# A change to a kernel

A Trainium2 kernel in raw Bass. Each change is traced through the code before it is run; then its result is given, and at the end why.

## The inputs

The reference program's inputs, by name, type and shape:

~~~text
L0_attn_x: float32 [4, 2048, 256]
L0_attn_qkv_w: float32 [256, 768]
L0_attn_qkv_b: float32 [768]
L0_attn_out_w: float32 [256, 256]
L0_attn_out_b: float32 [256]
L0_ffn_gate_w: float32 [16, 256]
L0_ffn_gate_bias: float32 [16]
L0_ffn_w1: float32 [16, 192, 256]
L0_ffn_w2: float32 [16, 256, 192]
L0_ffn_w3: float32 [16, 192, 256]
L0_ffn_ws1: float32 [192, 256]
L0_ffn_ws2: float32 [256, 192]
L0_ffn_ws3: float32 [192, 256]
L0_c: float32 [4, 256]
L0_wmod: float32 [256, 1536]
~~~

## The kernel

This version passes the check below. Parts that the changes do not touch are left out, as marked.

~~~python
from contextlib import ExitStack
import numpy as np
import concourse.bass as bass
from concourse import mybir
F32 = mybir.dt.float32
I32 = mybir.dt.int32
U32 = mybir.dt.uint32
BF16 = mybir.dt.bfloat16
ALU = mybir.AluOpType
ACT = mybir.ActivationFunctionType
AX = mybir.AxisListType
B, T, D, H, HD = 4, 2048, 256, 16, 16
N = B * T
NT = N // 128
E, I, G = 16, 192, 4
IH = I // 2
NE = E + 1
TOPK = 4
PARTS = 2
FIRST = (0, 32)
TILES = (32, 32)
MT = max(TILES)
NI = tuple(n * TOPK + E - 1 for n in TILES)
BIG = 1e30
EPS = 1e-5
XT, PT_, NP, XI, XS, YG, RB, XQ = 3, 3, 5, 5, 6, 3, 8, 6
OWN = 5
STEPS = [(c, kt) for c in range(4) for kt in range(4 * c + 4)]
W_PARTS = ((0, 3), (3, 6), (6, 9), (9, 12), (12, 15), (15, NE))
ROUTE_SLOTS = 167
LOADS = [(z, 64 * odd + row, odd, k, n) for odd in (0, 1)
         for z, row, k, n in ((0, 0, 0, 2), (0, 32, 0, 2), (1, 0, 0, 1), (1, 16, 0, 1), (1, 32, 1, 1), (1, 48, 1, 1))]
LOADS += [(z, 64 - 64 * odd + row, odd, k, 1) for odd in (0, 1) for z, row, k in ((0, 0, 2), (0, 16, 0), (1, 0, 0), (1, 16, 2))]
NL = len(LOADS)
class Arena:
    def __init__(self, nc, at, end=None):
        self.nc, self.at, self.end = nc, at, end
    def __call__(self, name, shape, dt):
        size = (int(np.prod(shape[1:])) * (2 if dt == BF16 else 4) + 31) // 32 * 32
        assert self.end is None or self.at + size <= self.end, name
        t = self.nc.alloc_sbuf_tensor_at(name, shape, dt, offset=self.at)
        self.at += size
        return t
class Sems(dict):
    def __init__(self, nc, ctx):
        self.nc, self.ctx = nc, ctx
    def __missing__(self, name):
        self[name] = self.ctx.enter_context(self.nc.semaphore(name))
        return self[name]
class Once:
    def __init__(self, eng):
        self.eng, self.seen = eng, {}
    def wait_ge(self, sem, value):
        if self.seen.get(sem.num, 0) < value:
            self.eng.wait_ge(sem, value)
            self.seen[sem.num] = value
class Order:
    def __init__(self):
        self.items, self.nth = [], {}
    def __call__(self, name, *at):
        seen = self.nth.setdefault(name, {})
        seen[at] = len(seen) + 1
        self.items.append((name, *at))
    def n(self, name, *at):
        return self.nth[name][at]
    def has(self, name, *at):
        return at in self.nth.get(name, {})
class Units:
    def __init__(self):
        self.count, self.names, self.bank, self.before = 0, [], {}, {}
        self.banks = [1, 7]
    def __call__(self, *item):
        n = len(self.banks)
        self.bank[item] = self.banks[self.count % n]
        self.before[item] = self.names[self.count - n] if self.count >= n else None
        self.names.append(item)
        self.count += 1
def max_items(g):
    for j in (0, 2):
        for t in range(16):
            for kc in range(t // 4 + 1):
                yield ("max", g, j, t, kc)
                yield ("max", g, j + 1, t, kc)
        for k in (j, j + 1):
            yield ("neg", g, k)
            yield ("nturn", g, k)
def plan():
# ... lines 88 to 90 left out
    def unit(name, *at):
        if name in ("max", "nturn", "o_proj", "o_turn", "o_logits", "cnt"):
            u(name, *at)
        o(name, *at)
# ... lines 95 to 122 left out
    def fill(c):
        nonlocal filled
        if c >= 8:
            filled += 1
            while len(early) > total - total * filled // 96:
                unit(*early.pop(0))
# ... lines 129 to 153 left out
    o("lo", 15)
    while early:
        unit(*early.pop(0))
    o("attend")
    u.banks = [4, 5, 6]
    late = []
    def tick():
        for x in list(late):
            x[0] -= 1
            if x[0] <= 0:
                late.remove(x)
                for item in x[1]:
                    o(*item)
    def project(b):
        stages = ("o_load", "o_proj", "o_x1", "o_stat", "o_h2", "o_turn", "o_logits")
        for it in range(16 + len(stages) - 1):
            for d in reversed(range(len(stages))):
                if 0 <= it - d < 16:
                    while stages[d] == "o_proj" and not o.has("on", b, 3, (it - d) // 4):
                        yield
                    unit(stages[d], b, it - d)
                    yield
    def route(p):
        o("route0", p)
        while not o.has("o_logits", (FIRST[p] + TILES[p] - 1) // 16, 15):
            yield
        o("sge", p)
        for k in range(ROUTE_SLOTS):
            if k in (81, 82):
                unit("cnt", p, k - 81)
            o("route", p, k)
            yield
    def scatter(p):
        o("zero", p)
        yield
        o("hs", p, 0)
        o("hs", p, 1)
        for z in range(E):
            o("zpad", p, z)
            yield
        for t in range(TILES[p]):
            for j in range(TOPK):
                o("scat", p, t, j)
                yield
            if t + 2 < TILES[p]:
                o("hs", p, t + 2)
    def chain(*gens):
        for f in gens:
            yield from f
    def drain(f):
        for _ in f:
            pass
    def pumped(pumps):
        for x in pumps:
            x[1] += x[2]
            while x[1] >= 1:
                x[1] -= 1
                next(x[0], None)
    pend = []
    def values(g, i):
        c, kt = STEPS[i]
        o("pv", g, i)
        if kt == 4 * c + 3:
            o("oc", g // 4, g % 4, c)
            late.append([6, [("inv", g // 4, g % 4, c)]])
            late.append([10, [("on", g // 4, g % 4, c)]])
    part0 = chain(route(0), scatter(0))
    proj = [project(b) for b in range(4)]
    for part in range(NL):
        o("loadg", 1, part)
    for g in range(16):
        pumps = []
        if g % 4 == 0 and g > 0:
            pumps.append([proj[g // 4 - 1], 0.0, 4])
        if g % 4 == 3:
            pumps.append([proj[g // 4], -8.0, 2])
        if g >= 8:
            pumps.append([part0, 0.0, 0.7 if g == 12 else 1.7 if g > 12 else 1.4])
        mu = list(max_items(g + 1)) if g < 15 else []
        done = 0
        first = 11 if g == 0 else 0
        for i in range(40):
            want = min(len(mu), -(-len(mu) * max(0, i + 1 - first) // (38 - first)))
            def maxima(upto):
                nonlocal done
                while done < upto:
                    unit(*mu[done])
                    done += 1
            maxima((done + want) // 4 * 2)
            for j in range(4):
                o("st", g, i, j)
                if j % 2:
                    o("exp", g, i, j // 2)
            maxima(want)
            if len(pend) == 2:
                values(*pend.pop(0))
            pend.append((g, i))
            if i >= 2:
                pumped(pumps)
            tick()
            part = (i - 12 if g == 0 else i - 4)
            if g < 14 and 0 <= part < NL:
                o("loadg", g + 2, part)
            if i == 8 and g < 15:
                o("loadv", g + 1)
            if g == 15 and 9 <= i < 27 and i % 3 == 0:
                o("w13", (i - 9) // 3)
        if g % 4 == 0 and g > 0:
            drain(proj[g // 4 - 1])
    drain(part0)
    for n in range(2):
        o("jload", n)
    while pend:
        values(*pend.pop(0))
    o("w2")
    u.banks = [7]
    while late:
        tick()
    o("experts")
    def collect(p):
        o("yg", p, 0)
        o("yg", p, 1)
        for t in range(TILES[p]):
            if t + 2 < TILES[p]:
                o("yg", p, t + 2)
            yield
            while p > 0 and not o.has("fin", t):
                yield
            for j in range(TOPK):
                if j:
                    yield
                o("comb", p, t, j)
    jobs = [("x", 0, i) for i in range(NI[0])]
    jobs += [("x", 1, i) for i in range(NI[1])]
    jobs += [("s", i // 32, i) for i in range(NT)]
    def run(n0, n1, *pumps):
        pumps = [[f, 0.0, rate] for f, rate in pumps]
        for n in range(n0, min(n0 + XQ - 1, n1)):
            if not o.has("jload", n):
                o("jload", n)
        for m in range(n0, n1 + 3):
            for n in range(max(n0, m - 3), min(m, n1 - 1) + 1):
                if m - n == 0:
                    o("jin", n)
                    if jobs[n][0] == "s":
                        o("xload", n)
                    if n + XQ - 1 < n1:
                        o("jload", n + XQ - 1)
                elif m - n == 1:
                    o("jgate", n)
                elif m - n == 2:
                    o("jturn", n)
                else:
                    o("jdown", n)
                    if jobs[n][0] == "s":
                        o("fin", jobs[n][2])
            pumped(pumps)
        for f in pumps:
            drain(f[0])
    run(0, NI[0], (chain(proj[3], route(1), scatter(1)), 2.65))
    o("second")
    run(NI[0], sum(NI), (collect(0), 1))
    run(sum(NI), len(jobs), (collect(1), 2.3))
    return o, u, jobs
def program(nc, x, wqk, wv, bqk, bv, wo, ob, gw, gbias, w13, w2, cT, wmod, ropec, ropes, consts, fconst, out):
    def scratch(name, shape, dt=F32):
        return nc.dram_tensor(name, shape, dt, kind="Internal").ap()
    parts_d = scratch("qk_parts", [B, H, 2, 3, HD, T], BF16)
    v_d = scratch("v_rows", [B, 4, 128, T // 128, 68])
    x1_d = scratch("x1_rows", [N, D])
    h2_d = scratch("h2_rows", [N, D])
    mod_d = scratch("mod_rows", [4, B, D])
    rd_d = scratch("rden_rows", [64, 4, 512])
    xg_d = [scratch(f"x_slots{p}", [(NI[p] + 1 + E) * 128, D]) for p in range(PARTS)]
    y_d = [scratch(f"y_slots{p}", [NI[p] * 128, D]) for p in range(PARTS)]
    o, u, jobs = plan()
    with ExitStack() as ctx:
        s = Sems(nc, ctx)
        PB = ctx.enter_context(nc.psum_tensor("PB", [128, 8, 512], F32))
        A = Arena(nc, (int(nc.sbuf_base) + 31) // 32 * 32)
        ident = A("ident", [128, 128], F32)
        pick = A("pick", [128, 2, 128], BF16)
        tri = A("tri", [128, 2, 128], BF16)
        mhalf = A("mhalf", [128, 4], F32)
        mT = A("mT", [128, 4, 4], F32)
        obB = A("obB", [128, 256], F32)
        wo_s = A("wo_s", [128, 4, 256], F32)
        mx = A("mx", [128, 4, 16, 4], F32)
        nm = A("nm", [128, 4, 16], F32)
        nh = A("nh", [16, 2, 2, 128], BF16)
        nh_end = A.at
        L = A("L", [128, NT, 16], F32)
        sidu = A("sidu", [128, NT, 4], U32)
        wts = A("wts", [128, NT, 4], F32)
        tile_es = A("tile_es", [33, NI[0] + 1], I32)
        tile_e = [tile_es[32 * p:32 * p + 1, :] for p in range(PARTS)]
        gw_s = A("gw_s", [128, 2, 16], F32)
        gbB = A("gbB", [128, 16], F32)
        FC = MT + NI[0] + 1 + 1 + 2 * E
# ... lines 353 to 366 left out
        rsf = A("rsf", [128, 2], F32)
        Rsg, Rsb, Rrk, Rcm, Rsa = (A(f"R{n}", [128, MT, 16], F32) for n in ("sg", "sb", "rk", "cm", "sa"))
        Rselb = A("Rselb", [128, MT, 16], BF16)
        Rwsum = A("Rwsum", [128, MT], F32)
# ... lines 371 to 376 left out
        ON = A("ON", [128, 4, T], F32)
        qo_at = A.at
        QO = A("QO", [128, 3, 4, T], BF16)
        ko_at = A.at
        KO = A("KO", [128, 3, 4, T], BF16)
        v_at = A.at
        V = A("V", [128, 2, 16, 68], F32)
        P = A("P", [128, NP, 2, 512], F32)
# ... lines 385 to 388 left out
        def A_(name, shape, dt, pools=pools):
            size = (int(np.prod(shape[1:])) * (2 if dt == BF16 else 4) + 31) // 32 * 32
            pool = next(p for p in [*pools, *late_pools] if p.at + size <= p.end)
            return pool(name, shape, dt)
        pt = [A_(f"pt{w}", [128, 3, 4, 512], BF16, late_pools) for w in range(PT_)]
        vst = A_("vst", [128, 2, 4, 4, 68], F32, late_pools)
# ... lines 395 to 427 left out
        A.at = qo_at + w_end
        W2 = [A("W20", [IH, NE, 256], F32)]
        GB = A("GB", [128, 4, 256], F32)
        assert A.at <= ko_at
        A.at = ko_at + w_end + 5 * 256 * 4
        W2.append(A("W21", [IH, NE, 256], F32))
        assert A.at <= v_at
        A.at = v_at
# ... lines 436 to 443 left out
        A.at = on_at
# ... lines 445 to 449 left out
        xch = x.rearrange("(c t p) d -> c p t d", t=4, p=128)
        def nb(step):
            c, kt = STEPS[step]
            q0 = max(c * 512, kt * 128)
            return (c + 1) * 512 - q0, q0 - c * 512
        def diag(step):
            return STEPS[step][1] >= 4 * STEPS[step][0]
        def chunk(g, i):
            return 4 * g + STEPS[i][0]
        def pbuf(g, i, p):
            return (2 * (40 * g + i) + p) % NP
        def pbuf_before(g, i, p):
            k = 2 * (40 * g + i) + p - NP
            return None if k < 0 else (k // 2 // 40, k // 2 % 40)
        def cut(g, i, p):
            return o.n("cut", g, i, p)
# ... lines 466 to 537 left out
        def last_with(count, key):
            return count[key]
        freed = {}
        for item, before in u.before.items():
# ... lines 542 to 560 left out
        def max_n(g, j):
            return o.n("max", g, j, 15, 3)
        pv_last = {g: o.n("pv", g, 39) for g in range(16)}
        n_logits = o.nth["o_logits"]
        def t_x1(i):
            return s[f"w_x1{i % XI}"], rows_done["w_x1", i]
        def t_h2(i):
            return s[f"w_h2{i % 3}"], rows_done["w_h2", i]
        y_bank = {n: 6 if n < NI[0] or (n - NI[0]) % 2 == 0 else 7 for n in range(len(jobs))}
        y_free = {n: n if n <= NI[0] else n - 1 for n in range(1, len(jobs))}
        block = ctx.enter_context(nc.Block())
        @block.sync
        def _(sync):
# ... lines 574 to 576 left out
            def load_x(c):
                sync.dma_start(xt[:, c % XT], xch[c]).then_inc(s[f"l_x{c % XT}"], 16)
            def load_xi(b, t):
                i = 16 * b + t
                sync.dma_start(xin[:, i % XI], x[128 * i:128 * i + 128, :]).then_inc(s[f"l_xi{i % XI}"], 16)
            for name, *at in o.items:
# ... lines 583 to 616 left out
                elif name == "loadg":
                    g, part = at
                    b, h0, k3 = g // 4, 4 * (g % 4), (g + 2) % 3
                    if g == 0:
                        for c in (1, 2, 3):
                            q.wait_ge(s[f"w_p{c % PT_}"], w_done[c])
                    elif g > 2:
                        q.wait_ge(s["pv"], pv_last[g - 3])
                    z, row, odd, k, n = LOADS[part]
                    sync.dma_start((QO, KO)[z][row:row + 16 * n, k3, odd:4:2, :],
                                   parts_d[b, h0 + odd:h0 + 4:2, z, k:k + n].rearrange("h k d t -> (k d) h t")
                                   ).then_inc(s[f"l_g{k3}"], 16)
                elif name == "loadv":
                    (g,) = at
                    if g == 0:
                        q.wait_ge(s["w_v0"], 32)
                        q.wait_ge(s["w_v1"], 32)
                    elif g > 1:
                        q.wait_ge(s["pv"], pv_last[g - 2])
                    sync.dma_start(V[:, g % 2], v_d[g // 4, g % 4]).then_inc(s[f"l_v{g % 2}"], 16)
                elif name == "attend":
                    for w in range(PT_):
                        q.wait_ge(s[f"w_p{w}"], n_w[w])
                    for k in (0, 1):
                        q.wait_ge(s[f"w_v{k}"], 8 * 16)
                    q.wait_ge(s["w_mod"], 16)
                    for j in range(4):
                        q.wait_ge(s[f"w_nm{j}"], 32)
                    q.wait_ge(s["nl"], 4)
                    q.wait_ge(s["hT"], 32)
                    q.wait_ge(s["obB"], 1)
                    q.wait_ge(s["l_o"], 48)
                    q.wait_ge(s["l_v0"], 16)
                    q.wait_ge(s["vb"], 32)
                    for k in (0, 1):
                        sync.dma_start(KO[96:98, k, 0:4:2, :], KO[96:98, 2, 0:4:2, :]).then_inc(s["l_ones"], 16)
                        sync.dma_start(KO[32:64, k, 1:4:2, :], KO[32:64, 2, 1:4:2, :]).then_inc(s["l_ones"], 16)
                        sync.dma_start(QO[34:64, k, 1:4:2, :], QO[34:64, 2, 1:4:2, :]).then_inc(s["l_ones"], 16)
                    sync.dma_start(gw_s[:, :, :], gw.rearrange("(k p) n -> p k n", p=128)).then_inc(s["l_rt"], 16)
                    sync.dma_start(fc_s[:, :], fconst).then_inc(s["l_rt"], 16)
                    sync.dma_start(gbB[:, :], gbias.partition_broadcast(128)).then_inc(s["l_rt"], 16)
                elif name == "oc":
                    b, gi, c = at
                    k, n = (4 * (4 * b + gi) + c) % 2, 4 * (4 * b + gi) + c
                    q.wait_ge(s["oc"], n + 1)
                    if n >= 2:
                        q.wait_ge(s["rd"], n - 1)
                    sync.dma_start(d16[:, k, :], osb[16:113:32, k, :].rearrange("p (a f) -> p a f", f=16)).then_inc(s[f"l_d{k}"], 16)
                elif name == "inv":
                    b, gi, c = at
                    n = 4 * (4 * b + gi) + c
                    k = n % 2
                    q.wait_ge(s["rd"], n + 1)
                    sync.dma_start(rd_d[n].rearrange("j (a f) -> (j a) f", f=16), r16[:, k, :]).then_inc(s[f"w_rd{k}"], 16)
                    q.wait_ge(s[f"w_rd{k}"], 16 * (n // 2 + 1))
                    if n >= 2:
                        q.wait_ge(s["on"], n - 1)
                    for j in range(4):
                        sync.dma_start(rden[32 * j:32 * j + 32, k, :], rd_d[n, j].partition_broadcast(32)).then_inc(s[f"l_rd{k}"], 16)
                elif name == "o_load":
                    b, t = at
                    i = 16 * b + t
                    if t == 0:
                        if b:
                            q.wait_ge(s["xg"], 16 * b)
                            q.wait_ge(s["h2"], 16 * b)
                        sync.dma_start(gaB[:, :], mod_d[0, b].partition_broadcast(128)).then_inc(s["l_ga"], 16)
                        sync.dma_start(modB[:, :, :], mod_d[2:4, b].partition_broadcast(128)).then_inc(s["l_mb"], 16)
                    if i >= XI:
                        q.wait_ge(s["xn2"], i - XI + 1)
                        q.wait_ge(*t_x1(i - XI))
# ... lines 688 to 698 left out
                elif name == "zero":
                    (p,) = at
                    q.wait_ge(s["zr"], p + 1)
                    for z in range(TILES[p] * TOPK, NI[p] + 1):
                        sync.dma_start(xg_d[p][128 * z:128 * z + 128, :], zr).then_inc(s[f"w_t{p}"], 16)
                elif name == "hs":
# ... lines 705 to 716 left out
                elif name == "jload":
                    (n,) = at
                    kind, p, i = jobs[n]
                    q.wait_ge(s["pv"], pv_last[14 if n < 3 else 15])
                    if n >= XQ:
                        q.wait_ge(s["jt"], n - XQ + 1)
                    if kind == "s":
                        q.wait_ge(*t_h2(i))
                        sync.dma_start(xq[n % XQ], h2_d[128 * i:128 * i + 128, :]).then_inc(s[f"l_q{n % XQ}"], 16)
                    else:
                        for k in range(3):
                            q.wait_ge(s[f"w_s{p}{k}"], s_last[p, k])
                        sync.dma_start(xq[n % XQ], xg_d[p][128 * i:128 * i + 128, :]).then_inc(s[f"l_q{n % XQ}"], 16)
                elif name == "xload":
                    (n,) = at
                    kind, p, i = jobs[n]
                    if n - XS >= sum(NI):
                        q.wait_ge(s["fin"], o.n("fin", jobs[n - XS][2]))
                    q.wait_ge(s["pv"], pv_last[15])
# ... lines 736 to 743 left out
                elif name == "fin":
                    (i,) = at
                    n = sum(NI) + i
                    q.wait_ge(s["fin"], o.n("fin", i))
                    sync.dma_start(out[128 * i:128 * i + 128, :], yo[:, n % 2]).then_inc(y_last[n][0], 16)
# ... lines 749 to 754 left out
        def _(pe):
# ... lines 756 to 758 left out
            def expert(n):
                kind, p, i = jobs[n]
                if kind != "x":
                    return slice(E, E + 1)
                if (p, i) not in regs:
                    k = min(RB, NI[p] + 1 - i)
                    half = i // RB % 2 * RB
                    pe.load(pe_regs[half:half + k], tile_e[p][:, i:i + k])
                    for j in range(k):
                        regs[p, i + j] = pe.snap(pe_regs[half + j], min_val=0, max_val=E)
                return bass.ds(regs[p, i], 1)
            for name, *at in o.items:
                item = (name, *at)
                if name == "mod":
                    q.wait_ge(s["l_wm"], 16)
                    q.wait_ge(s["c_v"], 3)
                    for n, (kind, f) in enumerate([(k, f) for k in (0, 1) for f in (0, 1)]):
                        for k in (0, 1):
                            col = kind * 256 + f * 128
                            mm = pe.matmul(PB[:, 7, 4 * n:4 * n + 4], wm_s[:, k, col:col + 128], sc[:, k, :], start=k == 0, stop=k == 1)
                    mm.then_inc(s["m_mod"], 1)
                elif name == "turn":
# ... lines 781 to 785 left out
                    for i in range(4):
                        mm = pe.transpose(PB[:, 0, 128 * i:128 * i + 128], xn[:, c % 2, i, 128 * f:128 * f + 128], ident[:, :])
                    mm.then_inc(s["tp"], 1)
                elif name == "gates":
                    for n, kind in enumerate((2, 5, 3, 4)):
                        for k in (0, 1):
                            mm = pe.matmul(PB[0:4, 1 + 5 * (n // 2), 256 * (n % 2):256 * (n % 2) + 256], sc[:, k, :],
                                           wm_s[:, k, kind * 256:kind * 256 + 256], start=k == 0, stop=k == 1)
                    mm.then_inc(s["m_gate"], 1)
# ... lines 795 to 797 left out
                    for gi in range(4):
                        mm = pe.matmul(PB[:, 7, 256:512], bvB[:, gi, :], wo_s[:, gi, :], start=gi == 0, stop=gi == 3)
                    mm.then_inc(s["m_bv"], 1)
                elif name == "qk":
                    c, m, f = at
                    if f == 0:
                        q.wait_ge(s["hT"], 2 * c + 2)
                        q.wait_ge(s["l_w"], 80)
                        if c:
                            q.wait_ge(s["rot"], 4 * (c - 1) + 2 * (m // 2) + 2)
                    mm = pe.matmul(PB[:, 2 + m, :], wqk_s[:, f, 128 * m:128 * m + 128], hT[:, c % 2, f, :], start=f == 0, stop=f == 1)
                    if f == 1:
                        mm.then_inc(s["qk"], 1)
                elif name == "v":
                    c, i = at
                    if i % 2 == 0:
                        if 2 * c + i // 2:
                            q.wait_ge(s["vb"], 2 * c + i // 2)
                        else:
                            q.wait_ge(s["gate"], 8)
                    for f in (0, 1):
                        mm = pe.matmul(PB[:, 6, 256 * (i % 2):256 * (i % 2) + 256], hT[:, c % 2, f, 128 * i:128 * i + 128],
                                       wv_s[:, f, :], start=f == 0, stop=f == 1)
                    if i % 2:
                        mm.then_inc(s["v"], 1)
                elif name == "attend":
                    q.wait_ge(s["rot"], 64)
                    q.wait_ge(s["vb"], 32)
                    q.wait_ge(s["hT"], 32)
                    q.wait_ge(s["nl"], 4)
                    q.wait_ge(s["mx"], max_n(0, 3))
                    q.wait_ge(s["p0"], 1)
                elif name == "max":
                    g, j, t, kc = at
                    k3, n = (g + 2) % 3, min(512, 128 * (t + 1) - 512 * kc)
                    bank = u.bank[item]
                    q.wait_ge(s[f"l_g{k3}"], 16 * NL * (g // 3 + 1))
                    if item in freed:
                        q.wait_ge(*freed[item])
                    half = slice(64 * (j % 2), 64 * (j % 2) + 64)
                    mm = pe.matmul(PB[:, bank, 0:n], QO[half, k3, j, 128 * t:128 * t + 128], KO[half, k3, j, 512 * kc:512 * kc + n],
                                   start=True, stop=True)
                    if kc == t // 4:
                        pe.matmul(PB[:, bank, n - 128:n], pick[half, 0, :], tri[half, 0, :], start=False, stop=True, skip_group_check=True)
                        mm = pe.matmul(PB[:, bank, n - 64:n], pick[half, 1, :], tri[half, 1, 64:128], start=False, stop=True,
                                       skip_group_check=True)
                    mm.then_inc(s["max"], 1)
                elif name == "nturn":
                    g, j = at
                    q.wait_ge(s["nm"], o.n("neg", g, j))
                    q.wait_ge(*freed[item])
                    pe.transpose(PB[0:16, u.bank[item], 0:128], nm[:, j, :], ident[:, :]).then_inc(s["nturn"], 1)
                elif name == "st":
                    g, i, j = at
                    c, kt = STEPS[i]
                    k3, p = (g + 2) % 3, j // 2
                    n, c0 = nb(i)
                    q0 = 512 * c + c0
                    q.wait_ge(s[f"l_g{k3}"], 16 * NL * (g // 3 + 1))
                    q.wait_ge(s[f"w_nm{j}"], 32 * (g + 1))
                    if g:
                        q.wait_ge(s["l_ones"], 96)
                    if o.n("exp", g, i, p) > 2:
                        q.wait_ge(s["exp"], o.n("exp", g, i, p) - 2)
                    rows = slice(0, 128 if j % 2 else 98)
                    mm = pe.matmul(PB[:, j, 0:n], KO[rows, k3, j, 128 * kt:128 * kt + 128], QO[rows, k3, j, q0:q0 + n],
                                   start=True, stop=True)
                    if j % 2:
                        mm.then_inc(s["st"], 1)
                elif name == "pv":
                    g, i = at
                    c, kt = STEPS[i]
                    n, c0 = nb(i)
                    for p in (0, 1):
                        if diag(i):
                            q.wait_ge(s["cut"], cut(g, i, p))
                        else:
                            q.wait_ge(s["exp"], o.n("exp", g, i, p))
                    q.wait_ge(s[f"l_v{g % 2}"], 16 * (g // 2 + 1))
                    if kt == 0:
                        if chunk(g, i):
                            q.wait_ge(s["oc"], chunk(g, i))
                        q.wait_ge(s["p0"], 1)
                    for j in range(4):
                        mm = pe.matmul(PB[32 * j:32 * j + 17, 7, c0:512], V[:, g % 2, kt, 17 * j:17 * j + 17],
                                       P[:, pbuf(g, i, j // 2), j % 2, 0:n], start=kt == 0, stop=True, skip_group_check=True)
                    mm.then_inc(s["pv"], 1)
                elif name == "o_proj":
                    b, t = at
                    bank = u.bank[item]
                    q.wait_ge(s["on"], o.n("on", b, 3, t // 4))
                    if u.bank[item] == 7:
                        q.wait_ge(s["oc"], 64)
                    if item in freed:
                        q.wait_ge(*freed[item])
                    for gi in range(4):
                        mm = pe.matmul(PB[:, bank, 0:256], ON[:, gi, 128 * t:128 * t + 128], wo_s[:, gi, :], start=gi == 0, stop=gi == 3)
                    mm.then_inc(s["proj"], 1)
                elif name == "o_turn":
                    b, t = at
                    i, bank = 16 * b + t, u.bank[item]
                    q.wait_ge(s["h2"], i + 1)
# ... lines 900 to 902 left out
                    for f in (0, 1):
                        mm = pe.transpose(PB[:, bank, 128 * f:128 * f + 128], h2t[:, i % 3, 128 * f:128 * f + 128], ident[:, :])
                    mm.then_inc(s["o_turn"], 1)
                elif name == "o_logits":
# ... lines 907 to 913 left out
                    for f in (0, 1):
                        mm = pe.matmul(PB[:, bank, 0:16], lT[:, f, :], gw_s[:, f, :], start=f == 0, stop=f == 1)
                    mm.then_inc(s["logits"], 1)
                elif name == "cnt":
# ... lines 918 to 920 left out
                    q.wait_ge(*freed[item])
                    pe.matmul(PB[:, u.bank[item], 0:512], (onesb, utri)[m][:, :], Rselb[:, :, :].rearrange("p t e -> p (t e)"),
                              start=True, stop=True).then_inc(s["cnt"], 1)
                elif name == "jin":
                    (n,) = at
                    k = n % 2
                    q.wait_ge(s[f"l_q{n % XQ}"], 16 * (n // XQ + 1))
                    if n >= 2:
                        q.wait_ge(s["xT"], n - 1)
                    else:
                        q.wait_ge(s["exp"], 1280)
                    for f in (0, 1):
                        mm = pe.transpose(PB[:, k, 128 * f:128 * f + 128], xq[n % XQ][:, 128 * f:128 * f + 128], ident[:, :])
                    mm.then_inc(s["jt"], 1)
                elif name == "jgate":
# ... lines 936 to 942 left out
                    for f in (0, 1):
                        mm = pe.matmul(PB[:, 2 + k, 0:2 * I], xT[:, k, f, :], W13[f][:, expert(n), :], start=f == 0, stop=f == 1)
                    mm.then_inc(s["gu"], 1)
                elif name == "jturn":
# ... lines 947 to 949 left out
                    if n >= 2:
                        q.wait_ge(s["haT"], n - 1)
                    else:
                        q.wait_ge(s["mx"], o.n("max", 15, 3, 15, 3))
                        q.wait_ge(s["nl"], 64)
                        q.wait_ge(s["cnt_v"], 2)
                    for f in (0, 1):
                        mm = pe.transpose(PB[0:IH, 4 + k, 128 * f:128 * f + 128], ha[:, k, IH * f:IH * f + IH], ident[:, :])
                    mm.then_inc(s["ht"], 1)
                elif name == "jdown":
# ... lines 960 to 973 left out
        def _(dve):
# ... lines 975 to 993 left out
            step = [0]
            def route(p):
                T0, PT = FIRST[p], TILES[p]
                sg, sb, rk, cm, sa, selb = (t[:, 0:PT, :] for t in (Rsg, Rsb, Rrk, Rcm, Rsa, Rselb))
# ... lines 998 to 1004 left out
                def prev():
                    if step[0]:
                        q.wait_ge(s["rt"], step[0])
                def done(ins):
                    step[0] += 1
                    ins.then_inc(s["rt"], 1)
                def tt(out, a, b, op):
                    prev()
                    done(dve.tensor_tensor(out, a, b, op))
                def ts(out, a, s1, s2, op0, op1=None):
                    prev()
                    if op1 is None:
                        done(dve.tensor_scalar(out, a, s1, s2, op0))
                    else:
                        done(dve.tensor_scalar(out, a, s1, s2, op0, op1))
                def stt(out, a, scalar, b, op0, op1):
                    prev()
                    done(dve.scalar_tensor_tensor(out=out, in0=a, scalar=scalar, in1=b, op0=op0, op1=op1))
                def cp(out, a):
                    prev()
                    done(dve.tensor_copy(out, a))
                def fill(out, value):
                    prev()
                    done(dve.memset(out, value))
                def add_up(out, a):
                    prev()
                    done(dve.tensor_reduce(out, a, AX.X, ALU.add))
                def ranks(vals, rank, tmp, n):
                    for d in range(1, n):
                        tt(tmp[:, :, 0:n - d], vals[:, :, 0:n - d], vals[:, :, d:n], ALU.is_ge)
                        yield
                        tt(rank[:, :, d:n], rank[:, :, d:n], tmp[:, :, 0:n - d], ALU.add)
                        yield
                        stt(rank[:, :, 0:n - d], rank[:, :, 0:n - d], 1.0, tmp[:, :, 0:n - d], ALU.add, ALU.subtract)
                        yield
# ... lines 1040 to 1162 left out
            for name, *at in o.items:
# ... lines 1164 to 1209 left out
                elif name == "rot":
                    c, z, half = at
                    tok = (c % 4) * 512
                    C, S = rC[:, tok:tok + 512], rS[:, tok:tok + 512]
# ... lines 1214 to 1235 left out
                elif name == "neg":
                    g, j = at
                    q.wait_ge(s["mx"], max_n(g, j))
                    dve.tensor_reduce(nm[:, j, :], mx[:, j], AX.X, ALU.max, negate=True).then_inc(s["nm"], 1)
                elif name == "nturn":
                    g, j = at
                    bank, n = u.bank[item], o.n(*item)
                    q.wait_ge(s["nturn"], n)
                    if j > 1:
                        q.wait_ge(s[f"w_nm{j - 2}"], 32 * (g + 1))
                    elif g:
                        q.wait_ge(s[f"w_nm{j + 2}"], 32 * g)
                    dve.tensor_copy(nh[:, j % 2, 0, :], PB[0:16, bank, 0:128]).then_inc(s["nh"], 1)
                    q.wait_ge(s["nh"], n)
# ... lines 1250 to 1269 left out
                elif name == "o_proj":
                    b, t = at
                    i = 16 * b + t
                    q.wait_ge(s["proj"], i + 1)
                    if i >= 2:
                        q.wait_ge(s["x1"], i - 1)
# ... lines 1276 to 1307 left out
                elif name == "comb":
# ... lines 1309 to 1311 left out
                    if j == 0:
                        q.wait_ge(s["proj"], 64)
                        if p:
                            q.wait_ge(s["yo"], sum(NI) + t + 1)
                        dve.tensor_scalar(acc[:, t, :], yg[:, k, 0, :], wts[:, i, 0:1], None, ALU.mult).then_inc(s["cb"], 1)
                    else:
# ... lines 1318 to 1349 left out
        def _(act):
# ... lines 1351 to 1353 left out
            for name, *at in o.items:
# ... lines 1355 to 1364 left out
                elif name == "vb":
                    c, z = at
                    q.wait_ge(s["v"], 2 * c + z + 1)
                    q.wait_ge(s["c_p"], 1)
                    if c >= 2:
                        q.wait_ge(s[f"w_v{c % 2}"], 16 * (c // 2))
# ... lines 1371 to 1386 left out
                elif name == "attend":
# ... lines 1388 to 1393 left out
                    q.wait_ge(s["w_mod"], 16)
                elif name == "exp":
                    g, i, p = at
                    n, c0 = nb(i)
                    q.wait_ge(s["st"], o.n(*item))
                    before = pbuf_before(g, i, p)
                    if before is not None:
                        q.wait_ge(s["pv"], o.n("pv", *before))
                    act.activation(P[:, pbuf(g, i, p), :, 0:n], PB[:, 2 * p:2 * p + 2, 0:n], ACT.Exp, scale=0.25).then_inc(s["exp"], 1)
                elif name == "oc":
                    b, gi, c = at
                    n = 4 * (4 * b + gi) + c
                    q.wait_ge(s["pv"], o.n("pv", 4 * b + gi, STEPS.index((c, 4 * c + 3))))
                    if n >= 2:
                        q.wait_ge(s["on"], n - 1)
# ... lines 1409 to 1417 left out
                elif name == "sge":
                    (p,) = at
                    q.wait_ge(s["L"], FIRST[p] + TILES[p])
                    if p:
                        q.wait_ge(s["w_t0"], 16 * (NI[0] + 1 - TILES[0] * TOPK))
                        q.wait_ge(s["w_z0"], 16 * E)
                        for k in range(3):
                            q.wait_ge(s[f"w_s0{k}"], s_last[0, k])
                    act.activation(Rsg[:, 0:TILES[p], :], L[:, FIRST[p]:FIRST[p] + TILES[p], :], ACT.Exp, scale=-1.0).then_inc(s["sge"], 1)
                elif name == "w2":
                    q.wait_ge(s["exp"], 1280)
                    for lo, hi in ((0, 6), (6, 12), (12, NE)):
                        for f in (0, 1):
                            act.dma_start(W2[f][:, lo:hi], w2[IH * f:IH * f + IH, lo:hi]).then_inc(s["l_ew2"], 16)
                elif name == "jin":
                    (n,) = at
                    k = n % 2
                    q.wait_ge(s["jt"], n + 1)
                    if n >= 2:
                        q.wait_ge(s["gu"], n - 1)
                    act.activation(xT[:, k], PB[:, k, 0:256].rearrange("p (f q) -> p f q", f=2), ACT.Copy).then_inc(s["xT"], 1)
                elif name == "jgate":
                    (n,) = at
                    k = n % 2
                    q.wait_ge(s["gu"], n + 1)
                    if n >= 2:
                        q.wait_ge(s["ha"], n - 1)
                    else:
                        q.wait_ge(s["pv"], pv_last[15])
                    act.activation(sl[:, k], PB[:, 2 + k, 0:I], ACT.Silu).then_inc(s["sl"], 1)
                elif name == "jturn":
                    (n,) = at
                    k = n % 2
                    q.wait_ge(s["ht"], n + 1)
                    if n >= 2:
                        q.wait_ge(s["dn"], n - 1)
                    act.activation(haT[:, k], PB[0:IH, 4 + k, 0:256].rearrange("p (f q) -> p f q", f=2), ACT.Copy).then_inc(s["haT"], 1)
        @block.gpsimd
        def _(pool):
            q = Once(pool)
            pool.memset(vst[:, :, :, :, :], 1.0).then_inc(s["c_p"], 1)
            q.wait_ge(s["c_p"], 1)
            pool.memset(KO[96:98, 2, 0:4:2, :], 1.0).then_inc(s["c_p"], 1)
            pool.memset(QO[32:64, 2, 1:4:2, :], 0.0).then_inc(s["c_p"], 1)
            pool.memset(KO[32:64, 2, 1:4:2, :], 0.0).then_inc(s["c_p"], 1)
            q.wait_ge(s["c_p"], 4)
            pool.memset(KO[32:34, 2, 1:4:2, :], 1.0).then_inc(s["c_p"], 1)
            q.wait_ge(s["c_p"], 5)
            for name, *at in o.items:
                item = (name, *at)
                if name == "norm":
                    (c,) = at
                    z = c % 2
                    q.wait_ge(s["ln"], 9 * c + 9)
                    q.wait_ge(s["c_k"], 5)
                    pool.tensor_tensor(rstd[:, z, :], ve[:, z, :], mhalf[:, :], ALU.pow).then_inc(s["rs"], 1)
                elif name == "gates":
                    q.wait_ge(s["l_o"], 48)
                    pool.tensor_copy(bvB[:, :, :], bv_s[:, :].unsqueeze(2).broadcast_to([128, 4, 128])).then_inc(s["bvB"], 1)
                elif name == "rot":
                    c, z, half = at
                    q.wait_ge(s["rot"], 4 * c + 2 * z + half + 1)
                    if c >= 2:
                        q.wait_ge(s["p_rest"], c - 1)
                    pool.tensor_tensor(r[:, c % 2, 2 * z + half, :], ta[:, half], tb[:, half],
                                       (ALU.subtract, ALU.add)[half]).then_inc(s["rsum"], 1)
                elif name == "hi":
                    (c,) = at
                    q.wait_ge(s["p_hi"], c + 1)
                    q.wait_ge(s["rsum"], 4 * c + 4)
                    if c >= 2:
                        q.wait_ge(*lo_done[c - 2])
                    pool.tensor_tensor(pe_[:, c % 2], r[:, c % 2], pt[c % PT_][:, 0], ALU.subtract).then_inc(s["p_rest"], 1)
                elif name == "lo" and not (at[0] < OWN or at[0] > 13):
                    (c,) = at
                    w = c % PT_
                    q.wait_ge(s["p_mid"], c + 1)
                    pool.tensor_tensor(pt[w][:, 2], pe_[:, c % 2], pt[w][:, 1], ALU.subtract).then_inc(s["lo_g"], 1)
                elif name == "nturn":
                    g, j = at
                    k3 = (g + 2) % 3
                    q.wait_ge(s["nl"], o.n(*item))
                    q.wait_ge(s[f"l_g{k3}"], 16 * NL * (g // 3 + 1))
                    row = 32 if j % 2 else 96
                    for k in (0, 1):
                        pool.dma_start(QO[row + k:row + k + 1, k3, j, :].rearrange("o (t q) -> o t q", q=128),
                                       nh[:, j % 2, k, :]).then_inc(s[f"w_nm{j}"], 16)
                elif name == "attend":
                    q.wait_ge(s["rot"], 64)
# ... lines 1507 to 1513 left out
                elif name == "route0" and at[0] == 0:
                    pool.memset(onesb[:, :], 1.0).then_inc(s["utri"], 1)
                    q.wait_ge(s["utri"], 1)
                    pool.affine_select(out=utri[:, :], in_=onesb[:, :], compare_op=ALU.is_gt, fill=0.0, base=0, pattern=[[1, 128]],
                                       channel_multiplier=-1).then_inc(s["utri"], 1)
                elif name == "exp" and diag(at[1]):
                    g, i, p = at
                    k = pbuf(g, i, p)
                    q.wait_ge(s["exp"], o.n(*item))
                    pool.affine_select(out=P[:, k, :, 0:128], in_=P[:, k, :, 0:128], compare_op=ALU.is_ge, fill=0.0, base=0,
                                       pattern=[[0, 2], [1, 128]], channel_multiplier=-1).then_inc(s["cut"], 1)
                elif name == "on":
# ... lines 1526 to 1529 left out
                    if b:
                        q.wait_ge(s["proj"], o.n("o_proj", b - 1, 4 * c + 3))
                    pool.tensor_tensor(ON[:, gi, 512 * c:512 * c + 512], osb[:, n % 2], rden[:, n % 2], ALU.mult).then_inc(s["on"], 1)
                elif name == "o_x1":
                    b, t = at
                    i = 16 * b + t
                    q.wait_ge(s["xo"], i + 1)
                    q.wait_ge(s["l_ga"], 16 * (b + 1))
                    pool.tensor_tensor(xo[:, i % 2], xo[:, i % 2], gaB[:, :], ALU.mult).then_inc(s["xg"], 1)
                    q.wait_ge(s["xg"], i + 1)
                    q.wait_ge(s[f"l_xi{i % XI}"], rows_done["l_xi", i])
                    pool.tensor_tensor(xin[:, i % XI], xo[:, i % 2], xin[:, i % XI], ALU.add).then_inc(s["x1"], 1)
                elif name == "o_stat":
                    b, t = at
# ... lines 1544 to 1546 left out
                    if i >= 2:
                        q.wait_ge(s["xn2"], i - 1)
                    pool.tensor_tensor(rsf[:, k:k + 1], vef[:, k:k + 1], mhalf[:, 0:1], ALU.pow).then_inc(s["rs2"], 1)
                elif name == "o_h2":
                    b, t = at
                    i = 16 * b + t
                    q.wait_ge(s["xn2"], i + 1)
                    q.wait_ge(s["l_mb"], 16 * (b + 1))
                    pool.tensor_tensor(h2t[:, i % 3], h2t[:, i % 3], modB[:, 1], ALU.mult).then_inc(s["md2"], 1)
                    q.wait_ge(s["md2"], i + 1)
                    pool.tensor_tensor(h2t[:, i % 3], h2t[:, i % 3], modB[:, 0], ALU.add).then_inc(s["h2"], 1)
                elif name == "zero":
                    (p,) = at
                    q.wait_ge(s["routed"], p + 1)
                    pool.memset(zr, 0.0).then_inc(s["zr"], 1)
                elif name == "zpad":
                    p, z = at
                    q.wait_ge(s["zr"], p + 1)
                    q.wait_ge(s[f"w_t{p}"], 16 * (NI[p] + 1 - TILES[p] * TOPK))
                    pool.indirect_dma_start(xg_d[p][:, :], bass.IndirectOffsetOnAxis(zidu[:, p, z:z + 1], 0), zr,
                                            None).then_inc(s[f"w_z{p}"], 16)
# ... lines 1568 to 1587 left out
def tables():
# ... lines 1589 to 1603 left out
    return np.ascontiguousarray(np.tile(c, (16, 1))), np.ascontiguousarray(np.tile(s, (16, 1))), cons, fcon
def kernel(L0_attn_x, L0_attn_qkv_w, L0_attn_qkv_b, L0_attn_out_w, L0_attn_out_b, L0_ffn_gate_w, L0_ffn_gate_bias,
# ... lines 1606 to 1641 left out
    args = {n: nc.dram_tensor(f"in_{n}", v.shape, mybir.dt.from_np(v.dtype), kind="ExternalInput").ap()
            for n, v in arrays.items()}
    args["out"] = nc.dram_tensor("out_0", (N, D), F32, kind="ExternalOutput").ap()
# ... lines 1645 to 1648 left out
~~~

## The check

Each version is built for the chip and then run in the instruction-level simulator with its race detector on. The run must end, and the outputs must be finite and agree with the reference within bounds. A version can fail by a data race, a semaphore race, a deadlock, NaN or inf, wrong values, a read of memory that it has not written, or a refusal by the build. The simulator fills memory that was never written with NaN and refuses most reads of bytes that still belong to an earlier tile.

## Change 1, to the kernel above

~~~diff
--- before.py
+++ after.py
@@ -239,14 +239,16 @@
                 while done < upto:
                     unit(*mu[done])
                     done += 1
-            maxima((done + want) // 4 * 2)
-            for j in range(4):
-                o("st", g, i, j)
-                if j % 2:
-                    o("exp", g, i, j // 2)
-            maxima(want)
+            o("st", g, i, 0)
+            maxima((done + want + 2) // 4 * 2)
+            o("st2", g, i, 0)
+            o("exp", g, i, 0)
             if len(pend) == 2:
                 values(*pend.pop(0))
+            o("st", g, i, 1)
+            maxima(want)
+            o("st2", g, i, 1)
+            o("exp", g, i, 1)
             pend.append((g, i))
             if i >= 2:
                 pumped(pumps)
@@ -310,7 +312,10 @@
             pumped(pumps)
         for f in pumps:
             drain(f[0])
-    run(0, NI[0], (chain(proj[3], route(1), scatter(1)), 2.65))
+    def once(name, *at):
+        while not o.has(name, *at):
+            yield
+    run(0, NI[0], (chain(proj[3], route(1)), 4), (chain(once("route", 1, ROUTE_SLOTS - 1), scatter(1)), 1.8))
     o("second")
     run(NI[0], sum(NI), (collect(0), 1))
     run(sum(NI), len(jobs), (collect(1), 2.3))
@@ -650,8 +655,7 @@
                     q.wait_ge(s["vb"], 32)
                     for k in (0, 1):
                         sync.dma_start(KO[96:98, k, 0:4:2, :], KO[96:98, 2, 0:4:2, :]).then_inc(s["l_ones"], 16)
-                        sync.dma_start(KO[32:64, k, 1:4:2, :], KO[32:64, 2, 1:4:2, :]).then_inc(s["l_ones"], 16)
-                        sync.dma_start(QO[34:64, k, 1:4:2, :], QO[34:64, 2, 1:4:2, :]).then_inc(s["l_ones"], 16)
+                        sync.dma_start(KO[32:34, k, 1:4:2, :], KO[32:34, 2, 1:4:2, :]).then_inc(s["l_ones"], 16)
                     sync.dma_start(gw_s[:, :, :], gw.rearrange("(k p) n -> p k n", p=128)).then_inc(s["l_rt"], 16)
                     sync.dma_start(fc_s[:, :], fconst).then_inc(s["l_rt"], 16)
                     sync.dma_start(gbB[:, :], gbias.partition_broadcast(128)).then_inc(s["l_rt"], 16)
@@ -848,22 +852,34 @@
                     q.wait_ge(*freed[item])
                     pe.transpose(PB[0:16, u.bank[item], 0:128], nm[:, j, :], ident[:, :]).then_inc(s["nturn"], 1)
                 elif name == "st":
-                    g, i, j = at
+                    g, i, p = at
                     c, kt = STEPS[i]
-                    k3, p = (g + 2) % 3, j // 2
+                    k3 = (g + 2) % 3
                     n, c0 = nb(i)
                     q0 = 512 * c + c0
                     q.wait_ge(s[f"l_g{k3}"], 16 * NL * (g // 3 + 1))
-                    q.wait_ge(s[f"w_nm{j}"], 32 * (g + 1))
+                    for j in (2 * p, 2 * p + 1):
+                        q.wait_ge(s[f"w_nm{j}"], 32 * (g + 1))
                     if g:
-                        q.wait_ge(s["l_ones"], 96)
+                        q.wait_ge(s["l_ones"], 64)
                     if o.n("exp", g, i, p) > 2:
                         q.wait_ge(s["exp"], o.n("exp", g, i, p) - 2)
-                    rows = slice(0, 128 if j % 2 else 98)
-                    mm = pe.matmul(PB[:, j, 0:n], KO[rows, k3, j, 128 * kt:128 * kt + 128], QO[rows, k3, j, q0:q0 + n],
-                                   start=True, stop=True)
-                    if j % 2:
-                        mm.then_inc(s["st"], 1)
+                    for j in (2 * p, 2 * p + 1):
+                        rows = slice(64 * (j % 2), 64 * (j % 2) + 64)
+                        pe.matmul(PB[:, j, 0:n], KO[rows, k3, j, 128 * kt:128 * kt + 128], QO[rows, k3, j, q0:q0 + n],
+                                  start=True, stop=False).then_inc(s["sa"], 1)
+                elif name == "st2":
+                    g, i, p = at
+                    c, kt = STEPS[i]
+                    k3 = (g + 2) % 3
+                    n, c0 = nb(i)
+                    q0 = 512 * c + c0
+                    q.wait_ge(s["sa"], 2 * o.n(*item))
+                    for j in (2 * p, 2 * p + 1):
+                        rows = slice(64 - 64 * (j % 2), 98 - 64 * (j % 2))
+                        mm = pe.matmul(PB[:, j, 0:n], KO[rows, k3, j, 128 * kt:128 * kt + 128], QO[rows, k3, j, q0:q0 + n],
+                                       start=False, stop=True)
+                    mm.then_inc(s["st"], 1)
                 elif name == "pv":
                     g, i = at
                     c, kt = STEPS[i]
@@ -1458,11 +1474,8 @@
             pool.memset(vst[:, :, :, :, :], 1.0).then_inc(s["c_p"], 1)
             q.wait_ge(s["c_p"], 1)
             pool.memset(KO[96:98, 2, 0:4:2, :], 1.0).then_inc(s["c_p"], 1)
-            pool.memset(QO[32:64, 2, 1:4:2, :], 0.0).then_inc(s["c_p"], 1)
-            pool.memset(KO[32:64, 2, 1:4:2, :], 0.0).then_inc(s["c_p"], 1)
-            q.wait_ge(s["c_p"], 4)
             pool.memset(KO[32:34, 2, 1:4:2, :], 1.0).then_inc(s["c_p"], 1)
-            q.wait_ge(s["c_p"], 5)
+            q.wait_ge(s["c_p"], 3)
             for name, *at in o.items:
                 item = (name, *at)
                 if name == "norm":
~~~

### Trace

1. The diff, hunk by hunk.
 - Plan, inner loop: four `st` items become `st`/`st2`/`exp` per pair p. `values` moves between the pairs, and the first `maxima` bound gains +2.
 - Plan, first `run`: one pump at 2.65 becomes `proj[3]`+`route(1)` at 4, plus `once`+`scatter(1)` at 1.8.
 - sync `attend`: copies of KO/QO rows 32:64 and 34:64 shrink to KO 32:34, on semaphore `l_ones`.
 - PE `st`/`st2`: the score matmul is split over row halves in banks 0..3, with new semaphore `sa`. `l_ones` threshold goes from 96 to 64.
 - pool start: two memsets and one wait go, and the final `c_p` wait is 3.

2. Do the split rows cover what was contracted before? By `LOADS`, even j has Q parts at rows 0:32 and 32:64, and K parts at 0, 16, 32, 48. The extras of `64 - 64 * odd + row` sit at 64:96. Rows 96,97 hold the `nh` values in QO and ones in KO. Old rows were 0:98. New rows are 0:64, then `slice(64 - 0, 98 - 0)` = 64:98, 34 rows. For odd j the first matmul takes 64:128 and the second 0:34, made of extras 0:32 and rows 32,33 (`row = 32 if j % 2`). Old rows 34:64 were zeros in both operands, so dropping them changes no sum. The sets agree.

3. Who writes each row read in `st2`, in each of the three slots? QO rows 96:98 and 32:34 come from the pool DMA in `nturn`, guarded by `w_nm{j}` >= 32(g+1) for both j of the pair. KO slot 2 comes from the pool memsets of 96:98 (even) and 32:34 (odd). Slots 0 and 1 come from the `attend` DMAs: 2 per k, 2 values of k, 4*16 = 64, exactly the new threshold. Group 0 uses slot (0+2)%3 = 2 and skips that wait. Its memsets precede the pool's own wait on `c_p` 3, hence its `w_nm` DMAs, on which PE waits. The sync copies also wait for `w_nm` 32 before reading slot 2. No row is read unwritten.

4. Does `c_p` still reach its waits? Increments are vst 1, KO 96:98 2, KO 32:34 3. The last two touch different partitions and different j (0:4:2 and 1:4:2), so the dropped wait at 4 ordered only memsets that overlapped on 32:64. ACT `vb` needs 1. Whether a left-out line waits for 4 or 5 cannot be checked. No printed wait exceeds 3.

5. Can the two row tiles meet in one bank? The Trainium skill's PSUM page says two TensorE writes from different row tiles into one bank collide, and issue order alone does not hold them apart. For p=0: j=0 rows 0:64 writes bank 0, j=1 rows 64:128 writes bank 1. Then `st2` j=0 rows 64:98 writes bank 0, j=1 rows 0:34 writes bank 1. Each first matmul carries `.then_inc(s["sa"], 1)`. The wait is `q.wait_ge(s["sa"], 2 * o.n(*item))`. First trip (0,0,0): n=1, wait 2 after increments 1,2. (0,0,1): n=2, wait 4. Middle trip (8,0,0): n=641, wait 1282. Last (15,39,1): n=1280, wait 2560. Each `st` stands immediately ahead of its `st2` in pair order, so the count can come only from matmuls up to that pair. That completion wait closes the collision.

6. Does accumulation survive what lies between? `start=True, stop=False` clears bank j and writes columns 0:n; `st2` with `start=False` uses the same j and 0:n. Between them stand only `maxima` units in banks 4,5,6 (`u.banks = [4, 5, 6]`), including `nturn`. `pv` on bank 7 lies outside both pairs, and pumps lie after the second. No foreign `first_mm` reaches banks 0..3.

7. Is bank reuse against ACT guarded? `exp` order is (g,i,0), (g,i,1), so n-2 is (g,i-1,p), the last reader of banks 2p,2p+1. `st` waits for that. At g=0,i=1,p=0: n=3, waits `exp` 1. At the last p=1: n=1280, waits 1278. `st` is now incremented once, on the odd j of `st2`, and ACT waits `o.n(*item)`: 1, 2, ..., 1280. The even matmul has no increment of its own on `st`, but the tensor page says matmuls of different row tiles also complete in program order, so the odd one's increment covers it.

8. Are the new operands legal? Both operands start at the same partition, 0 or 64, with 64 or 34 rows of bf16, n <= 512, fp32 output in one bank. `max` already used starts 0 and 64; 34 rows from 64 stay within the lower-right half 64:128. The tensor page allows start partitions 0/32/64/96. The tile position from start 64 fits.

9. Can the moved `values` make a cycle? At i, `exp(g,i,0)` needs P item 2(40g+i)-5, step i-3, whose `pv` was planned at i-1. `exp(g,i,1)` needs step i-2; that `pv` now comes before `st(i,1)`. `pv(i-2)` needs exps and cuts of i-2, all earlier. At a chunk end, ACT runs exp(i,0), `oc`, exp(i,1). `oc` waits on the `pv` just planned, and that `pv` needs nothing of exp(i,1). A `pv` with kt=0 needs the previous chunk's `oc`, planned an iteration before. For `oc` n, `on` n-1 concerns chunk n-2, at least 4+8=12 steps back against 10 ticks. No cycle appears.

10. Can the new `maxima` bound overrun? `mu` has 2*(2*40+4) = 168 items. With done=want=168: 338//4*2 = 168. With done=167, want=168: 337//4*2 = 168. With g=0 before i=11: 2//4*2 = 0, and g=15 likewise. The bound may pass an odd want by one, after which `maxima(want)` does nothing. The unit order and bank rotation are kept, each unit still waiting on `freed`.

11. Does the DMA refill race with the later `st2` reads? `loadg` waits `pv_last[g-3]`. That pv needs its exps, which need `st`, now raised by `st2`. PE's last read of the slot is therefore covered. `jin` still waits `exp` 1280 before bank 0.

12. Do the two pumps keep order? `once("route", 1, 166)` tests `(1,166)` in `o.nth`, the form emitted by `o("route", p, k)`. Until then it only yields. NI[0] is 143, so there are 146 trips. The first pump gives up to 584 yields, more than 112+167. After about 70 trips, 76*1.8 = 136 calls fall slightly short of 1+16+128 = 145, and `drain(f[0])` takes the rest. At the drain the first pump is drained first, so `once` cannot spin for ever. All `on` items are emitted before `experts`, so `project` does not spin either. Banks: projections and `cnt` use 7, while `y_bank` gives 6 to n < NI[0]. `zero` also waits `routed` p+1, so the faster rate overtakes nothing on printed lines.

13. Weighing: no printed line gives a certain or possible fault. The riskiest new access is the `st2` accumulation into a bank that another row tile has just written, closed by `q.wait_ge(s["sa"], 2 * o.n(*item))`. Remaining doubt is an unprinted wait on `c_p` and unprinted buffers around `scatter`. The forecast is that this version passes.

Verdict before the run: it passes the check (chance of passing: 83 in 100).

### Result

The version passed the check. It also gave the right result on a Trainium2 chip.

## Why change 1 passed

A near version failed with a data race:

~~~text
PsumBankConflict: PSUM bank conflict (core 0): PE WRITE(PB) and the earlier PE WRITE(PB) both use PSUM bank 0, partitions 0-31, and nothing orders them: the earlier instruction is PE instruction #697 and engine PE is only synchronized with PE instructions through #696. PSUM collision: two Tensor Engine matmuls from different row tiles (stationary operands at SBUF partitions 0 and 64, tiling mode 64x128) write the same PSUM bank quadrant (partitions 0-127 and 0-127) without ordering. The PE array runs different row tiles of one tiling mode concurrently; on trn2 this is NRT error 1004 (PSUM_COLLISION) at 4 or more fp32 columns per matmul and silently wrong sums at 1-2 columns.
[cut]
~~~

From that version to this one:

~~~diff
--- before.py
+++ after.py
@@ -240,11 +240,13 @@
                     unit(*mu[done])
                     done += 1
+            o("st", g, i, 0)
             maxima((done + want + 2) // 4 * 2)
-            o("st", g, i, 0)
+            o("st2", g, i, 0)
             o("exp", g, i, 0)
             if len(pend) == 2:
                 values(*pend.pop(0))
+            o("st", g, i, 1)
             maxima(want)
-            o("st", g, i, 1)
+            o("st2", g, i, 1)
             o("exp", g, i, 1)
             pend.append((g, i))
@@ -863,10 +865,19 @@
                     if o.n("exp", g, i, p) > 2:
                         q.wait_ge(s["exp"], o.n("exp", g, i, p) - 2)
-                    for part in (0, 1):
-                        for j in (2 * p, 2 * p + 1):
-                            row = 64 * ((j + part) % 2)
-                            rows = slice(row, row + (34 if part else 64))
-                            mm = pe.matmul(PB[:, j, 0:n], KO[rows, k3, j, 128 * kt:128 * kt + 128], QO[rows, k3, j, q0:q0 + n],
-                                           start=part == 0, stop=part == 1)
+                    for j in (2 * p, 2 * p + 1):
+                        rows = slice(64 * (j % 2), 64 * (j % 2) + 64)
+                        pe.matmul(PB[:, j, 0:n], KO[rows, k3, j, 128 * kt:128 * kt + 128], QO[rows, k3, j, q0:q0 + n],
+                                  start=True, stop=False).then_inc(s["sa"], 1)
+                elif name == "st2":
+                    g, i, p = at
+                    c, kt = STEPS[i]
+                    k3 = (g + 2) % 3
+                    n, c0 = nb(i)
+                    q0 = 512 * c + c0
+                    q.wait_ge(s["sa"], 2 * o.n(*item))
+                    for j in (2 * p, 2 * p + 1):
+                        rows = slice(64 - 64 * (j % 2), 98 - 64 * (j % 2))
+                        mm = pe.matmul(PB[:, j, 0:n], KO[rows, k3, j, 128 * kt:128 * kt + 128], QO[rows, k3, j, q0:q0 + n],
+                                       start=False, stop=True)
                     mm.then_inc(s["st"], 1)
                 elif name == "pv":
~~~

The riskiest place is the second half of each score sum. For j=0, `st` contracts rows 0:64 into bank 0, then `st2` contracts rows 64:98 into the same bank; j=1 has the halves reversed, in bank 1. The PSUM skill page states the rule that decides this: two TensorE writes from different row tiles must not meet in one bank and quadrant, and issue order alone does not keep them apart.

Each first matmul carries `.then_inc(s["sa"], 1)`, and `st2` begins with `q.wait_ge(s["sa"], 2 * o.n(*item))`. The first pair waits for 2 and the last, with n=1280, for 2560. Each `st` stands directly before its own `st2` in pair order, so these counts mean that both first halves have completed.

The near version ran `for part in (0, 1)` over both j with no semaphore between the parts. Its message names bank 0, stationary operands at partitions 0 and 64, and a PE synchronised only through #696 while the earlier write is #697. That is likely the j=0 matmul with `part` 0, met by j=0 with `part` 1.

The sum also survives the gap. Only `maxima` units, in banks 4, 5 and 6, stand between `st` and `st2`, so no other `start=True` clears banks 0 to 3.

The trace in hindsight. Step 5 decided it, by the collision rule and the `sa` wait; step 6 adds that the accumulation is left alone.

Step 12 is false in "fall slightly short of 1+16+128 = 145": it charges the pump with all 112 yields of `proj[3]`, but g=15 has already pumped it, in up to 68 calls. By hand about 61 yields remain, so `route(1)` ends near trip 57 and the scatter pump gets about 160 calls, enough for 145 before the drain.

Step 10 is false in "The bound may pass an odd want by one": `want` rises by at least 4 each time until 168, so this does not occur.

Step 4 rested on left-out lines for other `c_p` waits, step 12 for the scatter buffers. The result shows no fault there.

To carry over. When one contraction is split into matmuls of one tiling mode at different start partitions that accumulate in the same PSUM bank and quadrant, check for a wait that covers the first matmul's completion, or an explicit drain, before the second, and that nothing between them sends `start=True` to that bank and quadrant.
